# A change to a kernel

A Trainium2 kernel in raw Bass. Each change is traced through the code before it is run; then its result is given, and at the end why.

## The inputs

The reference program's inputs, by name, type and shape:

~~~text
x: float32 [2, 256, 256]
ctx_768: float32 [2, 4096, 192]
mask_BxS_bf1: bool [2, 256]
mask_BxS2_bf1: bool [2, 4096]
L0_xattn_Wq: float32 [256, 256]
L0_xattn_bq: float32 [256]
L0_xattn_Wk: float32 [192, 256]
L0_xattn_bk: float32 [256]
L0_xattn_Wv: float32 [192, 256]
L0_xattn_bv: float32 [256]
L0_xattn_Wo: float32 [256, 256]
L0_xattn_bo: float32 [256]
L0_attn_Uq: float32 [8, 32, 32]
L0_attn_Vq: float32 [8, 32, 32]
L0_attn_bq: float32 [8, 32]
L0_attn_Uk: float32 [8, 32, 32]
L0_attn_Vk: float32 [8, 32, 32]
L0_attn_bk: float32 [8, 32]
L0_attn_Uv: float32 [8, 32, 32]
L0_attn_Vv: float32 [8, 32, 32]
L0_attn_bv: float32 [8, 32]
L0_ffn_gate_w: float32 [16, 256]
L0_ffn_w1: float32 [16, 256, 128]
L0_ffn_w3: float32 [16, 256, 128]
L0_ffn_w2: float32 [16, 128, 256]
L1_xattn_Wq: float32 [256, 128]
L1_xattn_Wk: float32 [192, 128]
L1_xattn_Wv: float32 [192, 256]
L1_xattn_W_film_in: float32 [256, 512]
L1_xattn_b_film_in: float32 [512]
L1_xattn_W_film_out: float32 [256, 512]
L1_xattn_b_film_out: float32 [512]
L1_xattn_g_norm_in: float32 [256]
L1_xattn_b_norm_in: float32 [256]
L1_xattn_g_norm_out: float32 [256]
L1_xattn_b_norm_out: float32 [256]
L1_xattn_g_ffn: float32 [256]
L1_xattn_b_ffn: float32 [256]
L1_xattn_W1: float32 [256, 1024]
L1_xattn_b1: float32 [1024]
L1_xattn_W2: float32 [1024, 256]
L1_xattn_b2: float32 [256]
L1_xattn_log_dt: float32 [256]
L1_xattn_A_re: float32 [256, 64]
L1_xattn_A_im: float32 [256, 64]
L1_xattn_C_re: float32 [256, 64]
L1_xattn_C_im: float32 [256, 64]
L1_xattn_D_skip: float32 [256]
L1_xattn_mod_gate: float32 []
L1_attn_W_Q: float32 [8, 256, 32]
L1_attn_W_K: float32 [8, 256, 32]
L1_attn_W_V: float32 [8, 256, 32]
L1_attn_W_G: float32 [256, 256]
L1_attn_W_O: float32 [256, 256]
L1_attn_gn_weight: float32 [256]
L1_attn_gn_bias: float32 [256]
L1_ffn_W: float32 [32, 256, 256]
L1_ffn_b: float32 [32, 256]
L1_ffn_ids: int32 [8]
L1_ffn_weights: float32 [8]
~~~

## The kernel

This version passes the check below. Parts that the changes do not touch are left out, as marked.

~~~python
import math
import numpy as np
import concourse.bass as bass
from concourse import mybir
F32 = mybir.dt.float32
BF16 = mybir.dt.bfloat16
F32R = mybir.dt.float32r
I32 = mybir.dt.int32
U8 = mybir.dt.uint8
BYTES = {F32: 4, F32R: 4, BF16: 2, I32: 4, U8: 1}
ALU = mybir.AluOpType
ACT = mybir.ActivationFunctionType
AX = mybir.AxisListType
P = 128
D = 256
DC = 192
DCM = DC - P
NB = 2
S = 256
T = NB * S
NT = T // P
S2 = 4096
H0, D0 = 16, 16
BLK = 512
# ... lines 25 to 33 left out
EPS = 1e-5
class Flag:
    def __init__(self, sem, base):
        self.sem, self.base, self.n = sem, base, 0
    def up(self, ins, by=1):
        self.n += by
        return ins.then_inc(self.sem, by)
    def at(self, n):
        return self.sem, self.base + n
class Steps:
    def __init__(self, eng, own):
        self.eng, self.own, self.last = eng, own, None
    def do(self, ins, flag=None):
        flag = flag or self.own
        flag.up(ins)
        self.last = flag
    def wait(self):
        if self.last:
            self.eng.wait_ge(*self.last.at(self.last.n))
    def then(self, ins, flag=None):
        self.do(ins, flag)
        self.wait()
# ... lines 56 to 71 left out
def build(nc, ins, out):
    pe, act, dve, pool, sp = nc.tensor, nc.scalar, nc.vector, nc.gpsimd, nc.sync
# ... lines 74 to 76 left out
    def sb(name, shape, dt=F32):
        size = -(-math.prod(shape[1:]) * BYTES[dt] // 32) * 32
        spot[0] += size
        assert spot[0] <= END, (name, spot[0] - END)
        return nc.alloc_sbuf_tensor_at(name, shape, dt, offset=spot[0] - size)
    def phase_begins(at=None):
        marks.append(spot[0])
        spot[0] = spot[0] if at is None else at
        flags.append([])
    def phase_ends():
        nc.all_engine_barrier()
        spot[0] = marks.pop()
        idle.extend((f.sem, f.base + f.n) for f in flags.pop())
    def flag(name):
        f = Flag(*idle.pop(0)) if idle else Flag(nc.alloc_semaphore(name), 0)
        flags[-1].append(f)
        return f
    def run(*programs):
        with nc.allow_non_contiguous_dma(reason="short vectors and small transposed weights"):
            for program in programs:
                program()
    def row(name):
        return ins[name].rearrange("(a n) -> a n", a=1)
# ... lines 100 to 102 left out
    bank = nc.alloc_psum_tensor("bank", [P, 8, 512], F32)
    ident = sb("ident", [P, P])
# ... lines 105 to 108 left out
    xn = sb("xn", [P, NT, D])
    xT = sb("xT", [P, 2, T])
# ... lines 111 to 115 left out
    ln_var, ln_root, ln_made = flag("ln_var"), flag("ln_root"), flag("ln_made")
    turned, xT_made = flag("turned"), flag("xT_made")
    proj_made, x_added = flag("proj_made"), flag("x_added")
    vec = Steps(dve, flag("vec"))
# ... lines 120 to 129 left out
        ident_made.up(pool.affine_select(out=ident[:, :], in_=ident[:, :], compare_op=ALU.not_equal, fill=1.0,
                                         base=0, pattern=[[-1, P]], channel_multiplier=1))
    run(start_sync, start_pool, start_vector)
    def norm_stats(src):
        for i in range(NT):
            vec.do(dve.bn_stats(stats[:, i, :], src[:, i, :]))
        vec.wait()
        for i in range(NT):
            vec.do(dve.bn_aggr(mv[:, i, :], stats[:, i, :]))
        vec.wait()
# ... lines 140 to 146 left out
    def norm_vector(dst, src):
        norm_stats(src)
        norm_apply(dst, src)
    def norm_scalar(k):
        act.wait_ge(*ln_var.at(k + 1))
        ln_root.up(act.sqrt(rstd[:, :], rstd[:, :]))
    def turn_tensor(src, banks=(0, 1)):
        for kt in range(2):
            for i in range(NT):
                t = pe.transpose(bank[:, banks[kt], i * P:(i + 1) * P], src(i, kt), ident[:, :])
            turned.up(t)
    def turn_scalar(k, banks=(0, 1)):
        for kt in range(2):
            act.wait_ge(*turned.at(2 * k + kt + 1))
            xT_made.up(act.copy(xT[:, kt, :], bank[:, banks[kt], :]))
    def project_tensor(srcT, w, bias, first_bank):
        for i in range(NT):
            for kt in range(2):
                t = pe.matmul(bank[:, first_bank + i, 0:D], srcT[:, kt, i * P:(i + 1) * P], w[:, kt, :],
                              start=(kt == 0), stop=(kt == 1 and bias is None))
            if bias is not None:
                t = pe.matmul(bank[:, first_bank + i, 0:D], ones[0:1, 0:P], bias, start=False, stop=True)
            proj_made.up(t)
    def add_vector(k, first_bank):
        for i in range(NT):
            dve.wait_ge(*proj_made.at(NT * k + i + 1))
            vec.do(dve.tensor_tensor(x[:, i, :], bank[:, first_bank + i, 0:D], x[:, i, :], ALU.add), x_added)
    def tokens_of(a):
        return lambda i, kt: a[:, i, kt * P:(kt + 1) * P]
# ... lines 176 to 214 left out
        for dst, src in zip(wch, (are, aim)):
# ... lines 216 to 234 left out
        for k, dst in enumerate(s4_dst):
# ... lines 236 to 274 left out
    def keys_sync():
# ... lines 276 to 283 left out
        for name, at, n in WEIGHTS:
# ... lines 285 to 288 left out
        for n in range(NBLK):
# ... lines 290 to 292 left out
            cols = slice(blk * BLK, (blk + 1) * BLK)
# ... lines 294 to 418 left out
    def keys_tensor():
# ... lines 420 to 428 left out
        def turn_tokens(kt):
            if kt == 0:
                pe.wait_ge(*ln_made.at(4))
            else:
                pe.wait_ge(*xT_made.at(1))
# ... lines 434 to 436 left out
        def queries(mt):
            pe.wait_ge(*wq_in.at(32))
            pe.wait_ge(*xT_made.at(2))
# ... lines 440 to 479 left out
    G = 8
# ... lines 481 to 582 left out
    def heads_sync():
# ... lines 584 to 589 left out
        def load_keys(p, q):
            if p >= 2:
                sp.wait_ge(*st_made.at(UNITS * (p - 2) + 8 * (q + 1)))
            cols = slice(q * 1024, (q + 1) * 1024)
# ... lines 594 to 611 left out
    def heads_tensor():
        def max_step(p, u):
            at, c, qt = place[p, u], u // 2, u % 2
# ... lines 615 to 643 left out
        def scores(p, j):
            at = UNITS * p + 2 * j
            if j == 0:
                pe.wait_ge(*max_read.at(place[p, "rows"] + 1))
            if at >= 2:
                pe.wait_ge(*p_made.at(at - 1))
            for c in range(2):
                k0 = (2 * j + c) * P
                for a in range(2):
                    rows = slice(HALF_P * a, HALF_P * a + NROW)
                    t = pe.matmul(bank[:, 4 + (at + a) % 3, c * S:(c + 1) * S], ks[p % 2][rows, k0:k0 + P],
                                  qs[p % 3][rows, :], start=True, stop=True)
                    if c:
                        st_made.up(t)
        def weigh(p, g, a):
            at = UNITS * p + 4 * g
            b, h = p // (H0 // 2), 2 * p % H0 + a
            pe.wait_ge(*p_made.at(at + 3 + a))
            if g == 0 and a == 0 and p:
                pe.wait_ge(*oT_copied.at(p))
            for c in range(4):
                t = pe.matmul(bank[32 * c:32 * c + VW, 7, a * S:(a + 1) * S], V[:, b * NCH + 4 * g + c, h, :],
                              pT[:, (at + 2 * (c // 2) + a) % 8, c % 2 * S:(c % 2 + 1) * S],
                              start=(g == 0 and a == 0), stop=(g == G - 1 and a == 1))
            pv_made.up(t)
# ... lines 669 to 675 left out
        for at in range(place[1, LEAD - 1] + 1):
            pass_on(*passing[at])
        for p in range(NP_):
            for j in range(16):
# ... lines 680 to 684 left out
                if j % 2 and (p or j > 1):
                    last = G * p + j // 2 - 1
# ... lines 687 to 693 left out
        pe.wait_ge(*xT_made.at(4))
# ... lines 695 to 720 left out
    def heads_vector():
        def max_step(p, u):
            at, c, qt = place[p, u], u // 2, u % 2
# ... lines 724 to 726 left out
            if u == 15:
                dve.wait_ge(*max_read.at(at + 1))
                nmax_made.up(dve.tensor_reduce(nmax[:, :, :].rearrange("p t (a m) -> p a t m", a=2)[:, :, :, MAX_ROW],
                                               rmax[p % 2][:, :, :, :], AX.X, ALU.max, negate=True))
        def copy_rows(p):
            at = place[p, "rows"]
            dve.wait_ge(*max_made.at(at + 1))
            for a in range(2):
                r = HALF_P * a + MAX_ROW
                t = dve.tensor_copy(qs[p % 3][r:r + 1, :], bank[r:r + 1, 2 * (at % 2), 0:S])
            max_read.up(t)
        def divide(p):
# ... lines 739 to 743 left out
            den_made.up(dve.reciprocal(rden[:, :, :], o[:, :, :, D0]))
            dve.wait_ge(*den_made.at(p + 1))
            for a in range(2):
                for qt in range(2):
                    t = dve.tensor_scalar(ao[:, p, a, qt, :], o[:, a, qt, 0:D0], rden[:, a, qt:qt + 1], None, ALU.mult)
# ... lines 749 to 751 left out
        for q in range(4):
            fold_made.up(dve.tensor_copy(fold[32 * q:32 * q + 32, :], ident[0:32, 0:VW]))
# ... lines 754 to 762 left out
        for i in range(NT):
            b, qt = i // 2, i % 2
            aoc_made.up(dve.tensor_copy(aoc[:, i, :].rearrange("p (h a d) -> p h a d", h=H0 // 2, a=2),
                                        ao[:, b * H0 // 2:(b + 1) * H0 // 2, :, qt, :]))
        add_vector(0, 2)
    run(heads_sync, powers_pool, heads_vector, heads_scalar, heads_tensor)
    phase_ends()
    phase_ends()
    HA, DA = 8, 32
    phase_begins()
# ... lines 773 to 779 left out
    sA = sb("sA", [P, HA, S])
# ... lines 781 to 788 left out
    def low_sync():
        sp.wait_ge(*low_zeroed.at(6))
        low_in.up(sp.dma_start(lowbv[:, :], ins["L0_attn_bv"].rearrange("h d -> (h d)").rearrange("(a n) -> a n", a=1)), 16)
        for k, c in enumerate("qkv"):
            for h in range(HA):
                r = slice((h % 4) * DA, (h % 4 + 1) * DA)
                low_in.up(sp.dma_start(lowV[c][r, h // 4, r], ins["L0_attn_V" + c][h, :, :].rearrange("r d -> d r")), 16)
                low_in.up(sp.dma_start(lowU[c][r, h // 4, r], ins["L0_attn_U" + c][h, :, :].rearrange("d r -> r d")), 16)
            for m in range(2):
                low_in.up(sp.dma_start(lowb[:, k, m:m + 1],
                                       ins["L0_attn_b" + c][4 * m:4 * m + 4, :].rearrange("h (d a) -> (h d) a", a=1)), 16)
# ... lines 800 to 804 left out
    def low_tensor():
        def score_tile(i):
            for h in range(HA):
                r = slice((h % 4) * DA, (h % 4 + 1) * DA)
                t = pe.matmul(bank[:, h % 4, (h // 4) * S:(h // 4 + 1) * S], qk["q"][r, h // 4, i * P:(i + 1) * P],
                              qk["k"][r, h // 4, i // 2 * S:(i // 2 + 1) * S], start=True, stop=True)
            sA_scored.up(t)
        pe.wait_ge(*ln_made.at(4 * 2))
        turn_tensor(tokens_of(xn))
        pe.wait_ge(*low_in.at(16 * (1 + 3 * (2 * HA + 2))))
        pe.wait_ge(*xT_made.at(6))
        for k, c in enumerate("qkv"):
            for m in range(2):
                low_mid.up(pe.matmul(bank[:, 2 + m, :], lowV[c][:, m, :], xT[:, m, :], start=True, stop=True))
# ... lines 819 to 833 left out
        for i in range(NT):
# ... lines 835 to 838 left out
            for h in range(HA):
                for k in range(2):
                    t = pe.transpose(bank[:, 4 + h // 2, (h % 2) * S + k * P:(h % 2) * S + (k + 1) * P],
                                     sA[:, h, k * P:(k + 1) * P], ident[:, :])
# ... lines 843 to 851 left out
    def low_scalar():
        def exps(i):
# ... lines 854 to 856 left out
            for h in range(HA):
                sA_made.up(act.activation(sA[:, h, :], bank[:, h % 4, (h // 4) * S:(h // 4 + 1) * S], ACT.Exp,
                                          bias=mA[:, h:h + 1]))
        norm_scalar(1)
        turn_scalar(2)
        for k in range(3):
            for m in range(2):
                act.wait_ge(*low_mid.at(2 * k + m + 1))
                lowT_made.up(act.copy(lowT[:, m, :], bank[:, 2 + m, :]))
        act.wait_ge(*lowv_made.at(1))
        act.wait_ge(*vA_one.at(1))
        for i in range(NT):
            b, h = 6 + i // 2, (i % 2) * D
            vA_made.up(act.copy(vA[:, i, :, 0:DA], bank[:, b, h:h + D].rearrange("p (h d) -> p h d", h=HA)))
        for i in range(NT):
            exps(i)
    def low_vector():
        norm_vector(xn, x)
        dve.wait_ge(*low_in.at(16 * (1 + 3 * (2 * HA + 2))))
        for k, c in enumerate("qk"):
# ... lines 877 to 880 left out
        def maxima(i):
# ... lines 882 to 884 left out
            mA_made.up(dve.tensor_reduce(mA[:, :], bank[:, 0:4, :].rearrange("p c (a k) -> p a c k", a=2), AX.X, ALU.max,
                                         negate=True))
        maxima(0)
        for i in range(NT):
# ... lines 889 to 895 left out
            vec.then(dve.reciprocal(rA[:, :], o[:, :, DA]))
# ... lines 897 to 900 left out
        vec.wait()
    run(low_pool, low_sync, low_vector, low_scalar, low_tensor)
    phase_ends()
    NE, FI, TOP, PAD = 16, 128, 4, 4
    phase_begins()
# ... lines 906 to 919 left out
        flag(n) for n in ("gate_in", "gw_turned", "gwT_made", "lg_made", "nm_made", "prob_made", "gu_made", "gate_done",
                          "hid_done", "y_made", "y_added"))
    def moe_sync():
        gate_in.up(sp.dma_start(gwr[:, :], ins["L0_ffn_gate_w"]), 16)
        for e in range(NE):
            if e >= 4:
                sp.wait_ge(*y_made.at(e - 3))
            for k, w in enumerate((ins["L0_ffn_w1"], ins["L0_ffn_w3"])):
                w_in[e % 4].up(sp.dma_start(w13[e % 4][:, k, :, :], w[e].rearrange("(k p) i -> p k i", p=P)), 16)
            w_in[e % 4].up(sp.dma_start(w2e[e % 4][:, :], ins["L0_ffn_w2"][e]), 16)
    def moe_tensor():
        pe.wait_ge(*ln_made.at(4 * 3))
        turn_tensor(tokens_of(xn))
        pe.wait_ge(*gate_in.at(16))
        for kt in range(2):
            t = pe.transpose(bank[:, 2, kt * NE:(kt + 1) * NE], gwr[:, kt * P:(kt + 1) * P], ident[0:NE, 0:NE])
        gw_turned.up(t)
        pe.wait_ge(*gwT_made.at(1))
        pe.wait_ge(*xT_made.at(8))
        for i in range(NT):
            for kt in range(2):
                t = pe.matmul(bank[:, 3, i * NE:(i + 1) * NE], xT[:, kt, i * P:(i + 1) * P], gwT[:, kt, :],
                              start=(kt == 0), stop=(kt == 1))
        lg_made.up(t)
        def up(e):
            j = e % 2
            pe.wait_ge(*w_in[e % 4].at(48 * (e // 4 + 1)))
            if e >= 2:
                pe.wait_ge(*hid_done.at(e - 1))
            for k in range(2):
                for kt in range(2):
                    t = pe.matmul(bank[:, 2 * j + k, :], w13[e % 4][:, k, kt, :], xT[:, kt, :], start=(kt == 0), stop=(kt == 1))
            gu_made.up(t)
# ... lines 953 to 967 left out
    def moe_scalar():
        norm_scalar(2)
        turn_scalar(3)
# ... lines 971 to 978 left out
    def moe_vector():
        norm_vector(xn, x)
# ... lines 981 to 984 left out
        nm_made.up(dve.tensor_reduce(nm[:, :], lg[:, :, :], AX.X, ALU.max, negate=True))
# ... lines 986 to 988 left out
        vec.then(dve.reciprocal(den[:, :], den[:, :]))
        for i in range(NT):
            vec.do(dve.tensor_scalar(prob[:, i, 0:NE], prob[:, i, 0:NE], den[:, i:i + 1], None, ALU.mult))
        vec.wait()
        for i in range(NT):
            vec.do(dve.max(best[:, i, :], prob[:, i, :]))
        vec.wait()
        for k in range(PAD):
            vec.do(dve.memset(best[:, :, TOP + k:TOP + k + 1], -1.0 - k))
        vec.wait()
        for i in range(NT):
            vec.do(dve.match_replace(rest[:, i, :], best[:, i, :], prob[:, i, :], 0.0))
        vec.then(dve.tensor_reduce(den[:, :], best[:, :, 0:TOP], AX.X, ALU.add))
        vec.do(dve.reciprocal(den[:, :], den[:, :]))
        vec.then(dve.tensor_tensor(weight[:, :, :], prob[:, :, 0:NE], rest[:, :, 0:NE], ALU.subtract))
        for i in range(NT):
            vec.do(dve.tensor_scalar(weight[:, i, :], weight[:, i, :], den[:, i:i + 1], None, ALU.mult))
        vec.wait()
# ... lines 1007 to 1026 left out
    run(moe_sync, moe_vector, moe_scalar, moe_tensor)
    phase_ends()
    H1, D1, KTOP = 4, 32, 32
    phase_begins()
# ... lines 1031 to 1034 left out
    phase_begins()
    tabs = sb("tabs", [P, 4, 2, S])
    KT = sb("KT", [P, 2, D])
    wq1 = sb("wq1", [P, 2, P])
    m8 = sb("m8", [NB, S2], U8)
    mrow = sb("mrow", [NB, S2], BF16)
    q1f, q1r, q1p = sb("q1f", [P, T]), sb("q1r", [P, T]), sb("q1p", [P, 3, T], BF16)
    kst = sb("kst", [P, LA, 2, 32])
    mask_d = nc.dram_tensor("mask_d", [NB, S2], BF16).ap()
    q1_parts_d = nc.dram_tensor("q1_parts_d", [NB * P, 3, S], BF16).ap()
    K_d = nc.dram_tensor("K_d", [S, D], F32).ap()
# ... lines 1046 to 1049 left out
    def prep_sync():
        wq1_in.up(sp.dma_start(wq1[:, :, :], halves("L1_xattn_Wq")), 16)
        mask_in.up(sp.dma_start(m8[:, :], ins["mask_BxS2_bf1"]), 16)
        for k in range(2):
            tabs_in.up(sp.dma_start(tabs[:, k, :, :], ins["dft"][k].rearrange("(t p) n -> p t n", p=P)), 16)
        sp.wait_ge(*q1_split.at(1))
        for b in range(NB):
            q1_stored.up(sp.dma_start(q1_parts_d[b * P:(b + 1) * P, :, :], q1p[:, :, b * S:(b + 1) * S]), 16)
# ... lines 1058 to 1069 left out
    def prep_tensor():
        pe.wait_ge(*ln_made.at(4 * 4))
        turn_tensor(tokens_of(xt))
        pe.wait_ge(*wq1_in.at(16))
        pe.wait_ge(*xT_made.at(10))
        for kt in range(2):
            t = pe.matmul(bank[:, 2, :], wq1[:, kt, :], xT[:, kt, :], start=(kt == 0), stop=(kt == 1))
        q1_made.up(t)
        pe.wait_ge(*powers_made.at(1))
        for t_ in range(2):
            hs = slice(t_ * NSTATE, (t_ + 1) * NSTATE)
# ... lines 1081 to 1098 left out
    def prep_scalar():
        norm_scalar(3)
        turn_scalar(4)
        norm_scalar(4)
        act.wait_ge(*K_made.at(1))
        for q in range(4):
            rows = slice(32 * q, 32 * q + LB)
            kst_act.up(act.copy(kst[rows, :, 0, :].rearrange("p a g -> p g a"), kp[rows, 0, :, :]))
        for c in range(2):
            act.wait_ge(*Kf_made.at(c + 1))
            Kf_copied.up(act.copy(Kf[:, c, :, :].rearrange("p f d -> p (f d)"), bank[:, 4 + c, :]))
    def prep_vector():
        norm_vector(xt, x)
        vec.wait()
        norm_vector(xh, xt)
        dve.wait_ge(*q1_made.at(1))
        vec.then(dve.tensor_scalar(q1f[:, :], bank[:, 2, :], 1.0 / math.sqrt(D1), None, ALU.mult))
# ... lines 1116 to 1119 left out
        for q in range(4):
            rows = slice(32 * q, 32 * q + LB)
            kst_dve.up(dve.tensor_copy(kst[rows, :, 1, :].rearrange("p a g -> p g a"), kp[rows, 1, :, :]))
    run(prep_sync, prep_vector, prep_scalar, prep_tensor)
    phase_ends()
    phase_begins()
    NTL, NGRP = NB * 2 * H1, NB * 2
# ... lines 1127 to 1134 left out
    qA = sb("qA", [P, NB * H1, S], BF16)
    mq = sb("mq", [P, S2 // 2], BF16)
    qB = sb("qB", [P, NB * H1, S], BF16)
    pick = [sb(f"pick{r}", [P, P], BF16) for r in range(2 * NB)]
# ... lines 1139 to 1148 left out
    over_i = [sb(f"over_i{j}", [1, 1], I32) for j in range(2)]
# ... lines 1150 to 1153 left out
    aT = [xT[:, j, :].rearrange("p (c q) -> p c q", c=4) for j in range(2)]
    c0 = xn[:, :, 0:DC]
    tm8 = sb("tm8", [P, NT], U8)
    tmask = sb("tmask", [P, NT])
    ctxn_d = ins["ctx_768"].rearrange("b (c p) d -> b p c d", p=P)
# ... lines 1159 to 1185 left out
    def best_sync():
        def load_keys(b, h):
# ... lines 1188 to 1190 left out
            for s, part in enumerate((0, 1, 2, 0)):
# ... lines 1192 to 1194 left out
        mask1_in.up(sp.dma_start(mq[0:2 * NB, :], mask_d.rearrange("b (a n) -> (b a) n", a=2)), 16)
        qd = q1_parts_d.rearrange("(m d) s q -> d m s q", d=D1)
        for s, part in enumerate((0, 0, 0, 2)):
# ... lines 1198 to 1202 left out
        tm_in.up(sp.dma_start(tm8[:, :], ins["mask_BxS_bf1"].rearrange("b (t p) -> p (b t)", p=P)), 16)
        next_keys = {2: 0, 4: 1, 7: 2, 10: 3}
        for at in range(NQ * NGRP):
# ... lines 1206 to 1210 left out
    def best_tensor():
        def piece(t, k, nth, cut):
            b, qt, h = t // 8, t // H1 % 2, t % H1
            q = slice(qt * P, (qt + 1) * P)
# ... lines 1215 to 1217 left out
            keys = [slice((2 * k + c) * 512, (2 * k + c + 1) * 512) for c in range(2)]
# ... lines 1219 to 1241 left out
        def turn_quad(grp, n):
# ... lines 1243 to 1250 left out
            for c in range(4):
                k0 = (4 * n + c) * P
                m = pe.transpose(bank[:, 6, c * P:(c + 1) * P], total[grp % 3][:, k0:k0 + P], ident[:, :])
# ... lines 1254 to 1264 left out
        pe.wait_ge(*consts_made.at(2 * NB + 1))
# ... lines 1266 to 1288 left out
        for k, (lo, n) in enumerate(((0, P), (P, DCM))):
            for i in range(NT):
                if k == 0:
                    pe.wait_ge(*c0_masked.at(i + 1))
                m = pe.transpose(bank[0:n, 4 + k, i * P:(i + 1) * P], c0[:, i, lo:lo + n], ident[:, :])
            c0_turned.up(m)
    def best_scalar():
        def copy_scores(t, k):
# ... lines 1297 to 1303 left out
            s_taken.up(act.copy(home(t)[:, k * 1024:(k + 1) * 1024], bank[:, b0:b0 + 2, :].rearrange("p c n -> p (c n)")))
# ... lines 1305 to 1316 left out
        def mark_below(t, k):
            if t:
                act.wait_ge(*s_made.at(nth_cut(t - 1, k) + 1))
            part = slice(k * 1024, (k + 1) * 1024)
# ... lines 1321 to 1330 left out
        def copy_quad(grp, n):
# ... lines 1332 to 1335 left out
            aT_made.up(act.copy(xT[:, at % 2, :], bank[:, 6, :]))
        act.preload_act_table_set("natural_log_exp_and_others")
# ... lines 1338 to 1357 left out
        for k, n in enumerate((P, DCM)):
            act.wait_ge(*c0_turned.at(k + 1))
            c0T_made.up(act.copy(c0T[k][:, :], bank[0:n, 4 + k, :]))
    def best_vector():
# ... lines 1362 to 1366 left out
        def take8(dst, src, left, done):
            dve.wait_ge(*done.at(done.n))
            done.up(dve.max(dst, src))
            dve.wait_ge(*done.at(done.n))
            done.up(dve.match_replace(left, dst, src, LOW))
        def rounds(t):
# ... lines 1373 to 1378 left out
            dve.tensor_reduce(worst[:, :], cand[:, :, 7], AX.X, ALU.max)
# ... lines 1380 to 1405 left out
        def add_late(t, k):
            part = slice(k * 1024, (k + 1) * 1024)
# ... lines 1408 to 1420 left out
        for r in range(2 * NB):
            consts_made.up(dve.tensor_copy(pick[r][:, :], identb[:, r:r + 1].to_broadcast([P, P])))
# ... lines 1423 to 1440 left out
    def best_pool():
# ... lines 1442 to 1444 left out
        for t in range(LATE):
# ... lines 1446 to 1448 left out
            for k in range(4):
                part = slice(k * 1024, (k + 1) * 1024)
# ... lines 1451 to 1454 left out
    run(best_sync, best_pool, best_vector, best_scalar, best_tensor)
    phase_ends()
# ... lines 1457 to 1459 left out
    phase_begins()
    tabs = sb("film_tabs", [P, 4, 2, S])
# ... lines 1462 to 1472 left out
    Xf = sb("Xf", [P, 2, 2, NB, D])
    Yf = sb("Yf", [P, 2, 2, NB, D])
    tmpf = sb("tmpf", [P, NB, D])
    xt2 = sb("xt2", [P, NT, D])
    ffh = sb("ffh", [P, MT, T])
    VEC = {n: vecs[:, k, :] for k, n in enumerate(NAMES)}
# ... lines 1479 to 1483 left out
    def film_sync():
        film_in.up(sp.dma_start(wv1[:, :], ins["L1_xattn_Wv"][0:P, :]), 16)
        film_in.up(sp.dma_start(wv2[:, :], ins["L1_xattn_Wv"][P:DC, :]), 16)
        film_in.up(sp.dma_start(mgate[:, :], ins["L1_xattn_mod_gate"].rearrange("(a n) -> a n", a=1).to_broadcast([P, 1])), 16)
        for k, n in enumerate(("in", "out")):
            film_in.up(sp.dma_start(film[:, k, :, :], halves("L1_xattn_W_film_" + n)), 16)
            film_in.up(sp.dma_start(bfilm[:, k, :], row("L1_xattn_b_film_" + n)), 16)
        for k in range(4):
            film_tabs_in.up(sp.dma_start(tabs[:, k, :, :], ins["dft"][k].rearrange("(t p) n -> p t n", p=P)), 16)
        for k, n in enumerate(NAMES):
            vecs_in.up(sp.dma_start(vecs[:, k, :], row("L1_xattn_" + n).to_broadcast([P, D])), 16)
        ff_in.up(sp.dma_start(W1[:, :, :], halves("L1_xattn_W1")), 16)
        ff_in.up(sp.dma_start(W2[:, :, :], halves("L1_xattn_W2")), 16)
        ff_in.up(sp.dma_start(b2[:, :], row("L1_xattn_b2")), 16)
        ff_in.up(sp.dma_start(b1[:, :], ins["L1_xattn_b1"].rearrange("(k p) -> p k", p=P)), 16)
    def film_tensor():
# ... lines 1500 to 1504 left out
        for k in range(2):
            if k:
                pe.wait_ge(*mod_copied.at(NT))
            for i in range(NT):
                for kt in range(2):
                    pe.matmul(bank[:, 4 + i, :], ctT[:, kt, i * P:(i + 1) * P], film[:, k, kt, :], start=(kt == 0), stop=False)
                mod_made.up(pe.matmul(bank[:, 4 + i, :], ones[0:1, 0:P], bfilm[0:1, k, :], start=False, stop=True))
        xhv = xh[:, :, :].rearrange("p (b t) d -> p t b d", b=NB)
# ... lines 1513 to 1521 left out
        for nt in range(2):
            for k, (c, ft) in enumerate(((0, 0), (0, 1), (1, 0), (1, 1))):
# ... lines 1524 to 1527 left out
        turn_tensor(tokens_of(xh), banks=(2, 3))
        pe.wait_ge(*ff_in.at(64))
        pe.wait_ge(*xT_made.at(12))
        for m in range(MT):
            if m >= 2:
                pe.wait_ge(*ffh_made.at(m - 1))
            for kt in range(2):
                t = pe.matmul(bank[:, 2 + m % 2, :], W1[:, kt, m * P:(m + 1) * P], xT[:, kt, :], start=(kt == 0), stop=(kt == 1))
# ... lines 1536 to 1542 left out
    def film_scalar():
        for m in range(2):
            act.wait_ge(*ct_made.at(m + 1))
            ctT_made.up(act.copy(ctT[:, m, :], bank[:, m, :]))
# ... lines 1547 to 1551 left out
        for c in range(2):
            for ft in range(2):
                act.wait_ge(*Xf_made.at(2 * c + ft + 1))
                Xf_copied.up(act.copy(Xf[:, c, ft, :, :].rearrange("p b d -> p (b d)"), bank[:, c * 2 + ft, :]))
        norm_scalar(5)
        turn_scalar(5, banks=(2, 3))
# ... lines 1558 to 1561 left out
        norm_scalar(6)
    def film_vector():
        def affine(dst, src, g, b, i):
            vec.then(dve.tensor_tensor(dst[:, i, :], src[:, i, :], VEC[g], ALU.mult))
            vec.then(dve.tensor_tensor(dst[:, i, :], dst[:, i, :], VEC[b], ALU.add))
        def modulate(dst, k, i):
            vec.then(dve.scalar_tensor_tensor(dst[:, i, :], mod[:, k, i, 0:D], 1.0, dst[:, i, :], ALU.add, ALU.mult))
            vec.then(dve.tensor_tensor(dst[:, i, :], dst[:, i, :], mod[:, k, i, D:2 * D], ALU.add))
# ... lines 1570 to 1576 left out
        for ft in range(2):
            kb = [Kf[:, c, ft:ft + 1, :].to_broadcast([P, NB, D]) for c in range(2)]
            Xc, Xs = (Xf[:, c, ft, :, :] for c in range(2))
            for c, (a0, a1, op) in enumerate(((kb[0], kb[1], ALU.subtract), (kb[1], kb[0], ALU.add))):
                vec.then(dve.tensor_tensor(Yf[:, c, ft, :, :], Xc, a0, ALU.mult))
                vec.then(dve.tensor_tensor(tmpf[:, :, :], Xs, a1, ALU.mult))
                vec.then(dve.tensor_tensor(Yf[:, c, ft, :, :], Yf[:, c, ft, :, :], tmpf[:, :, :], op), Yf_made)
        dve.wait_ge(*y_back.at(1))
        for i in range(NT):
            b, nt = i // 2, i % 2
            vec.then(dve.tensor_tensor(xh[:, i, :], xh[:, i, :], VEC["D_skip"], ALU.mult))
            vec.then(dve.tensor_tensor(xh[:, i, :], bank[:, nt, b * D:(b + 1) * D], xh[:, i, :], ALU.add))
            modulate(xh, 1, i)
            vec.then(dve.tensor_tensor(xt2[:, i, :], xh[:, i, :], xt[:, i, :], ALU.add))
        norm_vector(xh, xt2)
        vec.wait()
        for i in range(NT):
            vec.then(dve.tensor_tensor(xh[:, i, :], xh[:, i, :], VEC["g_ffn"], ALU.mult))
            vec.then(dve.tensor_tensor(xh[:, i, :], xh[:, i, :], VEC["b_ffn"], ALU.add), hf_made)
        for i in range(NT):
            dve.wait_ge(*ff_down.at(i + 1))
            vec.then(dve.tensor_tensor(xt2[:, i, :], bank[:, 4 + i, 0:D], xt2[:, i, :], ALU.add))
        dve.wait_ge(*xT_made.at(12))
        norm_vector(xh, xt2)
        vec.wait()
        for i in range(NT):
            affine(xh, xh, "g_norm_out", "b_norm_out", i)
            vec.then(dve.tensor_tensor(x[:, i, :], x[:, i, :], xh[:, i, :], ALU.add))
    run(film_sync, film_vector, film_scalar, film_tensor)
# ... lines 1606 to 1611 stand in the diff
    rtab = sb("rtab", [P, 4, 2, S])
    rmask = sb("rmask", [P, 3, P])
    gnv = sb("gnv", [P, 2, D])
    qkr = {c: sb(f"qkr_{c}", [P, 2, T]) for c in "QK"}
# ... lines 1616 to 1629 stand in the diff
    def ret_sync():
        for c in "QKV":
            for k in range(2):
                ret_in.up(sp.dma_start(wr_[c][:, k, :].rearrange("p (h e) -> p h e", h=HR),
                                       ins["L1_attn_W_" + c][:, k * P:(k + 1) * P, :].rearrange("h p e -> p h e")), 16)
        for c in "GO":
            ret_in.up(sp.dma_start(wr_[c][:, :, :], halves("L1_attn_W_" + c)), 16)
        for k in range(4):
# ... lines 1638 to 1649 stand in the diff
        pe.wait_ge(*ret_in.at(16 * NRET))
        pe.wait_ge(*swapped.at(4))
        pe.wait_ge(*xT_made.at(14))
        for n, c in enumerate("QK"):
            for m in range(2):
                if n:
                    pe.wait_ge(*rot_done.at(m + 1))
                for k, w in enumerate((wr_[c], wsw[c])):
                    for kt in range(2):
                        t = pe.matmul(bank[:, 2 * m + k, :], w[:, kt, m * P:(m + 1) * P], xT[:, kt, :],
                                      start=(kt == 0), stop=(kt == 1))
                rot_made.up(t)
        for i in range(NT):
            for k, c in enumerate("VG"):
                for kt in range(2):
# ... lines 1665 to 1694 stand in the diff
        for i in range(NT):
# ... lines 1696 to 1709 stand in the diff
            for par in range(2):
                swapped.up(dve.tensor_copy(wsw[c][:, :, :].rearrange("p k (e two) -> p (k e) two", two=2)[:, :, par],
                                           wr_[c][:, :, :].rearrange("p k (e two) -> p (k e) two", two=2)[:, :, 1 - par]))
        for n, c in enumerate("QK"):
            for m in range(2):
                dve.wait_ge(*rot_made.at(2 * n + m + 1))
                ctab, stab = (rtab[:, 2 * n + k, m:m + 1, :].to_broadcast([P, NB, S]) for k in range(2))
                turned_q, raw_c, raw_s, part = (a.rearrange("p (b s) -> p b s", b=NB) for a in (
                    qkr[c][:, m, :], bank[:, 2 * m, :], bank[:, 2 * m + 1, :], rtmp[:, :]))
# ... lines 1719 to 1805 stand in the diff
    from concourse.bass_utils import run_bass_kernel_spmd as _run
    nc = _bacc.Bacc("TRN2", target_bir_lowering=False, num_devices=1)
    arrays, aps = {}, {}
    for name in inputs:
        a = _np.ascontiguousarray(inputs[name])
        if a.shape == ():
            a = a.reshape(1)
        if a.dtype == _np.bool_:
            a = a.view(_np.uint8)
        arrays["in_" + name] = a
        aps[name] = nc.dram_tensor("in_" + name, a.shape, mybir.dt.from_np(a.dtype), kind="ExternalInput").ap()
    for name, a in constants().items():
        arrays["in_" + name] = a
        aps[name] = nc.dram_tensor("in_" + name, a.shape, mybir.dt.from_np(a.dtype), kind="ExternalInput").ap()
    out = nc.dram_tensor("out_x", (NB, S, D), F32, kind="ExternalOutput").ap()
    build(nc, aps, out)
    r = _run(nc, [arrays], core_ids=[0])
    return r.results[0]["out_x"]
~~~

## The check

Each version is built for the chip and then run in the instruction-level simulator with its race detector on. The run must end, and the outputs must be finite and agree with the reference within bounds. A version can fail by a data race, a semaphore race, a deadlock, NaN or inf, wrong values, a read of memory that it has not written, or a refusal by the build. The simulator fills memory that was never written with NaN and refuses most reads of bytes that still belong to an earlier tile.

## Change 1, to the kernel above

~~~diff
--- before.py
+++ after.py
@@ -1606,6 +1606,8 @@
     phase_ends()
     phase_ends()
     HR, DR = 8, 32
+    NQD = 2 * NB
+    KA = 8
     phase_begins()
     wr_ = {c: sb(f"wr_{c}", [P, 2, D]) for c in "QKVGO"}
     wsw = {c: sb(f"wsw_{c}", [P, 2, D]) for c in "QK"}
@@ -1616,14 +1618,24 @@
     rtmp = sb("rtmp", [P, T])
     vr = sb("vr", [P, NT, D])
     gr = sb("gr", [P, NT, D])
-    sR = [sb(f"sR{j}", [P, 3, P]) for j in range(2)]
+    gnw, gnb = sb("gnw", [P, NT, D]), sb("gnb", [P, NT, D])
+    sR = [sb(f"sR{j}", [P, 4, 3, P]) for j in range(2)]
     yr = sb("yr", [P, NT, HR, DR])
-    gm, gv = sb("gm", [P, NT * HR]), sb("gv", [P, NT * HR])
-    ysq = sb("ysq", [P, NT * HR, DR])
+    gm, gv = sb("gm", [P, NT, HR]), sb("gv", [P, NT, HR])
+    ysq = sb("ysq", [P, 2 * HR, DR])
+    ids = sb("ids", [1, KA], I32)
+    wts = sb("wts", [P, KA])
+    wsel = sb("wsel", [P, KA, 2, D])
+    bsel = sb("bsel", [1, KA, D])
+    wmix = sb("wmix", [P, 2, D])
+    wmT = sb("wmT", [P, 2, D])
+    bmix = sb("bmix", [1, D])
     ret_in, rmask_one, rmask_made, swapped, rot_made, rot_done, vg_made, vg_copied = (flag(n) for n in (
         "ret_in", "rmask_one", "rmask_made", "swapped", "rot_made", "rot_done", "vg_made", "vg_copied"))
-    r_scored, r_masked, r_weighed, yr_copied, gv_made, gv_root, yr_made = (flag(n) for n in (
-        "r_scored", "r_masked", "r_weighed", "yr_copied", "gv_made", "gv_root", "yr_made"))
+    r_scored, r_masked, r_weighed, yr_copied, gv_made, gv_root, yr_made, gn_made = (flag(n) for n in (
+        "r_scored", "r_masked", "r_weighed", "yr_copied", "gv_made", "gv_root", "yr_made", "gn_made"))
+    ids_in, wsel_in, mixed, mix_turned, wmT_made, stored = (flag(n) for n in (
+        "ids_in", "wsel_in", "mixed", "mix_turned", "wmT_made", "stored"))
     NRET = 6 + 2 + 4 + 2
     def flat(a, i):
         return a[:, i, :, :].rearrange("p h d -> p (h d)")
@@ -1638,12 +1650,27 @@
             ret_in.up(sp.dma_start(rtab[:, k, :, :], ins["rotary"][k].rearrange("(t p) n -> p t n", p=P)), 16)
         for k, n in enumerate(("weight", "bias")):
             ret_in.up(sp.dma_start(gnv[:, k, :], row("L1_attn_gn_" + n).to_broadcast([P, D])), 16)
+        ids_in.up(sp.dma_start(ids[:, :], row("L1_ffn_ids")), 16)
+        ids_in.up(sp.dma_start(wts[:, :], row("L1_ffn_weights").to_broadcast([P, KA])), 16)
+        sp.wait_ge(*ids_in.at(32))
+        for k in range(KA):
+            a = sp.value_load(ids[0:1, k:k + 1], min_val=0, max_val=31)
+            wsel_in.up(sp.dma_start(wsel[:, k, :, :], ins["L1_ffn_W"][bass.ds(a, 1), :, :]
+                                    .rearrange("a (t p) d -> p (a t) d", p=P)), 16)
+            wsel_in.up(sp.dma_start(bsel[:, k, :], ins["L1_ffn_b"][bass.ds(a, 1), :]), 16)
+        sp.wait_ge(*x_added.at(3 * NT))
+        stored.up(sp.dma_start(out.rearrange("b (t p) d -> p (b t) d", p=P), x[:, :, :]), 16)
+        sp.wait_ge(*stored.at(16))
     def ret_pool():
         rmask_one.up(pool.memset(rmask[:, :, :], 1.0))
         pool.wait_ge(*rmask_one.at(1))
         for k in (0, 2):
             rmask_made.up(pool.affine_select(out=rmask[:, k, :], in_=rmask[:, k, :], compare_op=ALU.is_ge, fill=0.0, base=0,
                                              pattern=[[1, P]], channel_multiplier=-1))
+        pool.wait_ge(*ret_in.at(16 * NRET))
+        pool.wait_ge(*vg_copied.at(2 * NT))
+        for k, dst in enumerate((gnw, gnb)):
+            gn_made.up(pool.tensor_tensor(dst[:, :, :], gr[:, :, :], gnv[:, k:k + 1, :].to_broadcast([P, NT, D]), ALU.mult))
     def ret_tensor():
         pe.wait_ge(*ln_made.at(4 * 8))
         turn_tensor(tokens_of(xn))
@@ -1665,30 +1692,49 @@
                     t = pe.matmul(bank[:, 4 + i, k * D:(k + 1) * D], xT[:, kt, i * P:(i + 1) * P], wr_[c][:, kt, :],
                                   start=(kt == 0), stop=(kt == 1))
             vg_made.up(t)
+        def scores(n):
+            b, m = n // 2, n % 2
+            if n:
+                pe.wait_ge(*r_masked.at(n))
+            for lo, w, at in ((0, 2 * P, 0), (P, P, 2 * P)):
+                for h in range(4):
+                    r = slice(h * DR, (h + 1) * DR)
+                    t = pe.matmul(bank[:, h, at:at + w], qkr["K"][r, m, b * S + lo:b * S + lo + P],
+                                  qkr["Q"][r, m, b * S + lo:b * S + lo + w], start=True, stop=True)
+            r_scored.up(t)
+        def weigh(n):
+            b, m = n // 2, n % 2
+            pe.wait_ge(*r_masked.at(n + 1))
+            for h in range(4):
+                cols = slice((4 * m + h) * DR, (4 * m + h + 1) * DR)
+                s = sR[n % 2]
+                vv = [vr[:, b * 2 + kt, cols] for kt in range(2)]
+                o = [bank[:, 4 + 2 * b + qt, cols] for qt in range(2)]
+                pe.matmul(o[0], s[:, h, 0, :], vv[0], start=True, stop=True)
+                pe.matmul(o[1], s[:, h, 1, :], vv[0], start=True, stop=False)
+                t = pe.matmul(o[1], s[:, h, 2, :], vv[1], start=False, stop=True)
+            r_weighed.up(t)
         pe.wait_ge(*rot_done.at(4))
+        scores(0)
         pe.wait_ge(*vg_copied.at(2 * NT))
-        for b in range(NB):
-            for h in range(HR):
-                n, j = b * HR + h, h % 2
-                if n >= 2:
-                    pe.wait_ge(*r_masked.at(n - 1))
-                rs = slice((h % 4) * DR, (h % 4 + 1) * DR)
-                def kq(c, lo, w):
-                    return qkr[c][rs, h // 4, b * S + lo:b * S + lo + w]
-                pe.matmul(bank[:, j, 0:2 * P], kq("K", 0, P), kq("Q", 0, 2 * P), start=True, stop=True)
-                r_scored.up(pe.matmul(bank[:, j, 2 * P:3 * P], kq("K", P, P), kq("Q", P, P), start=True, stop=True))
-                pe.wait_ge(*r_masked.at(n + 1))
-                if b and h == 0:
-                    pe.wait_ge(*yr_copied.at(2))
-                vv = [vr[:, b * 2 + kt, h * DR:(h + 1) * DR] for kt in range(2)]
-                o = [bank[:, 2 + qt, h * DR:(h + 1) * DR] for qt in range(2)]
-                pe.matmul(o[0], sR[j][:, 0, :], vv[0], start=True, stop=True)
-                pe.matmul(o[1], sR[j][:, 1, :], vv[0], start=True, stop=False)
-                r_weighed.up(pe.matmul(o[1], sR[j][:, 2, :], vv[1], start=False, stop=True))
-        pe.wait_ge(*yr_made.at(NT))
+        for n in range(NQD):
+            if n + 1 < NQD:
+                scores(n + 1)
+            weigh(n)
+        pe.wait_ge(*mixed.at(1))
+        for kt in range(2):
+            for ot in range(2):
+                t = pe.transpose(bank[:, 2 + kt, ot * P:(ot + 1) * P], wmix[:, ot, kt * P:(kt + 1) * P], ident[:, :])
+            mix_turned.up(t)
+        pe.wait_ge(*yr_made.at(NB))
         turn_tensor(lambda i, kt: flat(yr, i)[:, kt * P:(kt + 1) * P])
         pe.wait_ge(*xT_made.at(16))
         project_tensor(xT, wr_["O"], None, 4)
+        pe.wait_ge(*ln_made.at(4 * 9))
+        turn_tensor(tokens_of(xn))
+        pe.wait_ge(*wmT_made.at(2))
+        pe.wait_ge(*xT_made.at(18))
+        project_tensor(xT, wmT, bmix[0:1, :], 4)
     def ret_scalar():
         norm_scalar(7)
         turn_scalar(6)
@@ -1696,14 +1742,32 @@
             act.wait_ge(*vg_made.at(i + 1))
             vg_copied.up(act.copy(vr[:, i, :], bank[:, 4 + i, 0:D]))
             vg_copied.up(act.activation(gr[:, i, :], bank[:, 4 + i, D:2 * D], ACT.Silu))
+        act.preload_act_table_set("sqrt_and_others")
         for b in range(NB):
-            act.wait_ge(*r_weighed.at(HR * (b + 1)))
-            for qt in range(2):
-                yr_copied.up(act.copy(flat(yr, b * 2 + qt), bank[:, 2 + qt, 0:D]))
-        act.wait_ge(*gv_made.at(1))
-        gv_root.up(act.sqrt(gv[:, :], gv[:, :]))
+            act.wait_ge(*r_weighed.at(2 * (b + 1)))
+            yr_copied.up(act.copy(yr[:, 2 * b:2 * b + 2, :, :].rearrange("p t h d -> p t (h d)"), bank[:, 4 + 2 * b:6 + 2 * b, 0:D]))
+            act.wait_ge(*gv_made.at(b + 1))
+            gv_root.up(act.sqrt(gv[:, 2 * b:2 * b + 2, :], gv[:, 2 * b:2 * b + 2, :]))
+        for kt in range(2):
+            act.wait_ge(*mix_turned.at(kt + 1))
+            wmT_made.up(act.copy(wmT[:, kt, :], bank[:, 2 + kt, 0:D]))
         turn_scalar(7)
+        norm_scalar(8)
+        turn_scalar(8)
     def ret_vector():
+        wm = wmix[:, :, :].rearrange("p t d -> p (t d)")
+        def mix():
+            dve.wait_ge(*wsel_in.at(16 * 2 * KA))
+            vec.then(dve.tensor_scalar(wm, wsel[:, 0, :, :].rearrange("p t d -> p (t d)"), wts[:, 0:1], None, ALU.mult))
+            vec.then(dve.tensor_scalar(bmix[:, :], bsel[:, 0, :], wts[0:1, 0:1], None, ALU.mult))
+            for k in range(1, KA):
+                last = mixed if k == KA - 1 else None
+                vec.then(dve.scalar_tensor_tensor(wm, wsel[:, k, :, :].rearrange("p t d -> p (t d)"), wts[:, k:k + 1], wm,
+                                                  ALU.mult, ALU.add))
+                vec.then(dve.scalar_tensor_tensor(bmix[:, :], bsel[:, k, :], wts[0:1, k:k + 1], bmix[:, :],
+                                                  ALU.mult, ALU.add), last)
+                if k in (3, 5):
+                    yield
         norm_vector(xn, x)
         dve.wait_ge(*ret_in.at(16 * NRET))
         for c in "QK":
@@ -1719,87 +1783,40 @@
                 vec.then(dve.tensor_tensor(turned_q, raw_c, ctab, ALU.mult))
                 vec.then(dve.tensor_tensor(part, raw_s, stab, ALU.mult))
                 vec.then(dve.tensor_tensor(qkr[c][:, m, :], qkr[c][:, m, :], rtmp[:, :], ALU.add), rot_done)
+        mixing = mix()
         dve.wait_ge(*rmask_made.at(2))
-        for n in range(NB * HR):
-            j = n % 2
+        for n in range(NQD):
             dve.wait_ge(*r_scored.at(n + 1))
             if n >= 2:
                 dve.wait_ge(*r_weighed.at(n - 1))
-            r_masked.up(dve.tensor_tensor(sR[j][:, :, :].rearrange("p c q -> p (c q)"), bank[:, j, 0:3 * P],
-                                          rmask[:, :, :].rearrange("p c q -> p (c q)"), ALU.mult))
-        y3 = yr[:, :, :, :].rearrange("p t h d -> p (t h) d")
-        def per_head(a):
-            return a[:, :].rearrange("p (n a) -> p n a", a=1).to_broadcast([P, NT * HR, DR])
-        dve.wait_ge(*yr_copied.at(4))
-        vec.then(dve.tensor_reduce(gm[:, :], y3, AX.X, ALU.add))
-        vec.then(dve.tensor_scalar(gm[:, :], gm[:, :], 1.0 / DR, None, ALU.mult))
-        vec.then(dve.tensor_tensor(y3, y3, per_head(gm), ALU.subtract))
-        vec.then(dve.tensor_tensor(ysq[:, :, :], y3, y3, ALU.mult))
-        vec.then(dve.tensor_reduce(gv[:, :], ysq[:, :, :], AX.X, ALU.add))
-        gv_made.up(dve.tensor_scalar(gv[:, :], gv[:, :], 1.0 / DR, EPS, ALU.mult, ALU.add))
-        dve.wait_ge(*gv_root.at(1))
-        vec.then(dve.reciprocal(gv[:, :], gv[:, :]))
-        vec.then(dve.tensor_tensor(y3, y3, per_head(gv), ALU.mult))
-        for i in range(NT):
-            vec.then(dve.tensor_tensor(flat(yr, i), flat(yr, i), gnv[:, 0, :], ALU.mult))
-            vec.then(dve.tensor_tensor(flat(yr, i), flat(yr, i), gnv[:, 1, :], ALU.add))
-            vec.then(dve.tensor_tensor(flat(yr, i), flat(yr, i), gr[:, i, :], ALU.mult), yr_made)
+            r_masked.up(dve.tensor_tensor(sR[n % 2][:, :, :, :].rearrange("p h c q -> p h (c q)"), bank[:, 0:4, 0:3 * P],
+                                          rmask[:, :, :].rearrange("p (a c) q -> p a (c q)", a=1).to_broadcast([P, 4, 3 * P]),
+                                          ALU.mult))
+            next(mixing, None)
+        def per_head(a, b):
+            return a[:, 2 * b:2 * b + 2, :].rearrange("p t (h a) -> p (t h) a", a=1).to_broadcast([P, 2 * HR, DR])
+        for b in range(NB):
+            y3 = yr[:, 2 * b:2 * b + 2, :, :].rearrange("p t h d -> p (t h) d")
+            y2 = yr[:, 2 * b:2 * b + 2, :, :].rearrange("p t h d -> p t (h d)")
+            m2, v2 = (a[:, 2 * b:2 * b + 2, :].rearrange("p t h -> p (t h)") for a in (gm, gv))
+            dve.wait_ge(*yr_copied.at(b + 1))
+            vec.then(dve.tensor_reduce(m2, y3, AX.X, ALU.add))
+            vec.then(dve.tensor_scalar(m2, m2, 1.0 / DR, None, ALU.mult))
+            vec.then(dve.tensor_tensor(y3, y3, per_head(gm, b), ALU.subtract))
+            vec.then(dve.tensor_tensor(ysq[:, :, :], y3, y3, ALU.mult))
+            vec.then(dve.tensor_reduce(v2, ysq[:, :, :], AX.X, ALU.add))
+            gv_made.up(dve.tensor_scalar(v2, v2, 1.0 / DR, EPS, ALU.mult, ALU.add))
+            if b == 0:
+                dve.wait_ge(*gn_made.at(2))
+            dve.wait_ge(*gv_root.at(b + 1))
+            vec.then(dve.reciprocal(v2, v2))
+            vec.then(dve.tensor_tensor(y3, y3, per_head(gv, b), ALU.mult))
+            vec.then(dve.tensor_tensor(y2, y2, gnw[:, 2 * b:2 * b + 2, :], ALU.mult))
+            vec.then(dve.tensor_tensor(y2, y2, gnb[:, 2 * b:2 * b + 2, :], ALU.add), yr_made)
         add_vector(1, 4)
+        norm_vector(xn, x)
+        add_vector(2, 4)
     run(ret_sync, ret_pool, ret_vector, ret_scalar, ret_tensor)
-    phase_ends()
-    KA = 8
-    phase_begins()
-    ids = sb("ids", [1, KA], I32)
-    wts = sb("wts", [P, KA])
-    wsel = sb("wsel", [P, KA, 2, D])
-    bsel = sb("bsel", [1, KA, D])
-    wmix = sb("wmix", [P, 2, D])
-    wmT = sb("wmT", [P, 2, D])
-    bmix = sb("bmix", [1, D])
-    ids_in, wsel_in, mixed, mix_turned, wmT_made, stored = (flag(n) for n in (
-        "ids_in", "wsel_in", "mixed", "mix_turned", "wmT_made", "stored"))
-    def adapt_sync():
-        ids_in.up(sp.dma_start(ids[:, :], row("L1_ffn_ids")), 16)
-        ids_in.up(sp.dma_start(wts[:, :], row("L1_ffn_weights").to_broadcast([P, KA])), 16)
-        sp.wait_ge(*ids_in.at(32))
-        for k in range(KA):
-            a = sp.value_load(ids[0:1, k:k + 1], min_val=0, max_val=31)
-            wsel_in.up(sp.dma_start(wsel[:, k, :, :], ins["L1_ffn_W"][bass.ds(a, 1), :, :]
-                                    .rearrange("a (t p) d -> p (a t) d", p=P)), 16)
-            wsel_in.up(sp.dma_start(bsel[:, k, :], ins["L1_ffn_b"][bass.ds(a, 1), :]), 16)
-        sp.wait_ge(*x_added.at(3 * NT))
-        stored.up(sp.dma_start(out.rearrange("b (t p) d -> p (b t) d", p=P), x[:, :, :]), 16)
-        sp.wait_ge(*stored.at(16))
-    def adapt_tensor():
-        pe.wait_ge(*ln_made.at(4 * 9))
-        turn_tensor(tokens_of(xn))
-        pe.wait_ge(*mixed.at(1))
-        for kt in range(2):
-            for ot in range(2):
-                t = pe.transpose(bank[:, 2 + kt, ot * P:(ot + 1) * P], wmix[:, ot, kt * P:(kt + 1) * P], ident[:, :])
-            mix_turned.up(t)
-        pe.wait_ge(*wmT_made.at(2))
-        pe.wait_ge(*xT_made.at(18))
-        project_tensor(xT, wmT, bmix[0:1, :], 4)
-    def adapt_scalar():
-        norm_scalar(8)
-        turn_scalar(8)
-        for kt in range(2):
-            act.wait_ge(*mix_turned.at(kt + 1))
-            wmT_made.up(act.copy(wmT[:, kt, :], bank[:, 2 + kt, 0:D]))
-    def adapt_vector():
-        wm = wmix[:, :, :].rearrange("p t d -> p (t d)")
-        norm_vector(xn, x)
-        dve.wait_ge(*wsel_in.at(16 * 2 * KA))
-        vec.then(dve.tensor_scalar(wm, wsel[:, 0, :, :].rearrange("p t d -> p (t d)"), wts[:, 0:1], None, ALU.mult))
-        vec.then(dve.tensor_scalar(bmix[:, :], bsel[:, 0, :], wts[0:1, 0:1], None, ALU.mult))
-        for k in range(1, KA):
-            last = mixed if k == KA - 1 else None
-            vec.then(dve.scalar_tensor_tensor(wm, wsel[:, k, :, :].rearrange("p t d -> p (t d)"), wts[:, k:k + 1], wm,
-                                              ALU.mult, ALU.add))
-            vec.then(dve.scalar_tensor_tensor(bmix[:, :], bsel[:, k, :], wts[0:1, k:k + 1], bmix[:, :], ALU.mult, ALU.add), last)
-        add_vector(2, 4)
-    run(adapt_sync, adapt_vector, adapt_scalar, adapt_tensor)
 def kernel(**inputs):
     import numpy as _np
     import concourse.bacc as _bacc
~~~

### Trace

1. The hunks in order.
 - `NQD = 4` is added and `KA = 8` moves ahead of the phase.
 - Allocation: adds `gnw`, `gnb`, a four-head `sR`, a halved `ysq`, 3-D `gm`/`gv`, and the adapter buffers `ids` to `bmix`, plus `gn_made` and six adapter flags.
 - `ret_sync` gains the adapter loads and the final store; `ret_pool` gains two products into `gnw`/`gnb`.
 - `ret_tensor`: scores in banks 0-3, outputs in banks 4-7, the mix transposes in banks 2-3, then the adapter projection in banks 4-7.
 - `ret_scalar`: per-batch copy and root, `wmT`, `norm_scalar(8)`, `turn_scalar(8)`.
 - `ret_vector`: the generator `mix`, quad masking, per-batch group norm, then `add_vector(1, 4)`, `norm_vector(xn, x)`, `add_vector(2, 4)`.
 - The adapter phase goes, and with it `phase_ends()`, which calls `nc.all_engine_barrier()`.

2. Space. Per partition in bytes: `wr_` 10240, `wsw` 4096, `rtab` 8192, `qkr` 8192, `gnw` and `gnb` 8192, `sR` 12288, `wsel` 16384, `bsel` 8192. The remainder (`rmask`, `gnv`, `rtmp`, `vr`, `gr`, `yr`, `ysq`, `wmix`, `wmT`, `bmix` and small ones) is about 25 KiB. The phase comes to about 100 KiB. The base buffers are partly left out, so no total is formed; against the 208 KiB the Trainium skill's SBUF page calls usable, nothing is near an edge.

3. Scores and masks. `scores(0)` follows `pe.wait_ge(*rot_done.at(4))`, so the vector reads of banks 0-3 are finished. Head h uses rows 32h to 32h+31 and writes bank h only, so different row tiles never share a bank. Each bank receives columns 0:256, then 256:384, both `start=True` with no open accumulation.
 Trip n=0: `scores(1)` waits `r_masked` 1, then `weigh(0)` waits 1. Trip n=2: `scores(3)` waits 3, `weigh(2)` waits 3. Last: `weigh(3)` waits 4. Vector masking n=2 waits `r_scored` 3 and `r_weighed` 1, which frees `sR[0]`; n=3 waits `r_weighed` 2. The mask operand is [128,4,384], as are the PSUM read and the output, with only one PSUM tensor input. These counts agree.

4. Output banks. Could `weigh` overwrite V/G results in banks 4-7? `pe.wait_ge(*vg_copied.at(2 * NT))` waits 8, the number of scalar reads, before any `weigh`. In `o[1]` the accumulating pair is adjacent, so no other `start=True` intervenes in its bank. Scalar copies banks 4-5 after `r_weighed` 2 while the PE goes on in banks 6-7. The next PE write to banks 4-7 comes behind `yr_made.at(NB)`, and vector has by then waited for `yr_copied` 2. No bank conflict.

5. The mix generator. `next` at n=0 runs through k=3 and yields; n=1 runs to k=5; n=2 finishes k=7 and raises `mixed`; n=3 receives `None`. The wait is 16*2*8 = 256, matching sixteen loads at 16. `wm` and `bmix` are updated through `vec.then`, so each step waits for the one before. PE writes banks 2-3 for the transpose after `r_masked` 4, and scalar copies each after its `mix_turned` count. `wmT` and `bmix` are thus written before `project_tensor` reads them.

6. Group norm. Pool reads `gr` and `gnv` after `vg_copied` 8 and all of `ret_in`, in SBUF only. Vector waits `gn_made` 2 before reading `gnw`/`gnb`. Per b, `gv_made` is b+1, then the scalar root, then `gv_root` b+1. The second use of `ysq` follows completed `vec.then` steps. y*(w*g) + bias*g equals the former (y*w+bias)*g.
 `yr_made` totals 2, as the PE waits.

7. Cycles. PE waits `mixed`, vector waits only loads and scores; vector waits `gv_root` 2, and scalar reaches it after `r_weighed` 4, already issued before PE's `mixed` wait. Scalar then takes `mix_turned`, then `turned` 15 and 16. No engine waits on a later step of its own waiter. SP waits `x_added` 12, which is three calls of four adds. No deadlock.

8. The second norm, where the removed barrier stood. The new neighbours are
 `add_vector(1, 4)` / `norm_vector(xn, x)`.
 `add_vector` does `vec.do(dve.tensor_tensor(x[:, i, :], bank[...], x[:, i, :], ALU.add), x_added)`: it raises `x_added` to 5, 6, 7, 8 and never waits on it. `dve.wait_ge(*proj_made.at(NT * k + i + 1))` orders against PE and what PE had waited for, and PE had not waited for these adds.
 `norm_vector` calls `norm_stats` first, whose opening instruction is `vec.do(dve.bn_stats(stats[:, i, :], src[:, i, :]))` with `src` = `x`. Its first `vec.wait()` stands after the four `bn_stats`.
 Does any wait on `x_added` lie between? `Steps.do` only increments and sets `last`; `bn_stats` then replaces `last` with the `vec` flag. No wait is found.

9. Does vector issue order supply it? The Trainium skill's Vector engine page states that the drain between vector instructions does not make a same-engine read-after-write safe and that a semaphore is the ordering to use, though it also notes one intervening operation removed the staleness it measured. Here three instructions lie between the write of `x[:, 3, :]` and its `bn_stats`, so values could come out right; still, no semaphore orders the pair.
 The kernel treats such pairs as needing waits: `norm_vector(xt, x)`, `vec.wait()`, `norm_vector(xh, xt)` in `prep_vector`, and `dve.wait_ge(*den_made.at(p + 1))` after vector's own reciprocal. Before the change, the barrier of `phase_ends()` stood between the add and the norm. The suspicion holds: four unordered write/read pairs on `x`.

10. Remaining places. `xn` is rewritten after its earlier PE transposes, which precede the `rot_made` matmuls that vector waited for. `turn_scalar(8)` rewrites `xT` after `turned` 17 and 18, behind the first projection on PE. The second projection waits `ln_made` 36. `add_vector(2, 4)` rewrites `x` only after `proj_made`, which follows that norm.

11. Weighing. Banks, counts, shapes and waits close everywhere except at the seam of the merged phases. There `bn_stats` reads `x` that `add_vector(1, 4)` wrote on the same engine, with no wait on `x_added`. This is missing on every schedule, so the forecast is a reported data race on `x`. The remaining doubt is whether the detector accepts vector program order.

Verdict before the run: it fails with a data race (chance of passing: 9 in 100).

### Result

The version failed with a data race.

~~~text
RaceCondition: Single-core race (core 0)
READ(x_53) without proper synchronization with prior op WRITE(x_53) which is DVE instruction #1735, but this READ is only synchronized with DVE instructions through #1734.
Prior Instruction I-15118 : DVE TensorTensor wait:S[proj_made]>=5 out=[dt.float32@x_53_set:[[1024, 128], [1, 256]]] in=[dt.float32@bank_set+2048:[[4096, 128], [1, 256]], dt.float32@x_53_set:[[1024, 128], [1, 256]]] op=AluOpType.add  update:S[x_added]++1
Current Instruction I-15125 : DVE BNStats out=[dt.float32@stats_56_set:[[24, 128], [1, 6]]] in=[dt.float32@x_53_set:[[1024, 128], [1, 256]]]  update:S[vec]++1
~~~

## Trying a fix

Step 8 found this fault, and step 9 held it open. WRITE I-15118, DVE #1735, waiting on proj_made>=5, is the i=0 add of add_vector(1, 4). READ I-15125 is the first BNStats, synchronized only through #1734. A wait for x_added 8 must stand between them.

~~~diff
--- before.py
+++ after.py
@@ -1815,4 +1815,5 @@
             vec.then(dve.tensor_tensor(y2, y2, gnb[:, 2 * b:2 * b + 2, :], ALU.add), yr_made)
         add_vector(1, 4)
+        vec.wait()
         norm_vector(xn, x)
         add_vector(2, 4)
~~~

After add_vector(1, 4), vec.last is x_added with count 8, so vec.wait() covers all four adds before any bn_stats reads x. The adds depend only on proj_made 5 to 8, which PE raises before it waits for ln_made 36, so no deadlock arises. The last add_vector follows proj_made of the second projection and needs no more. The remaining risk is a fault in the merged phase that the race hid, perhaps in left-out lines. Chance of passing: 90 in 100.

The patched version passed the check.

The run confirms that the wait closes the reported race and that none was hidden behind it; the patched version was not run on a chip. The patch cures the fault at its seam, and the merge stays whole. Two phrases before the run are wrong. Step 9 had not "held it open", since it ends that "The suspicion holds". The reported pair alone did not need "A wait for x_added 8": `x_added` 5 orders it, and 8 is the count that orders all four adds.

## Why change 1 failed

The deciding rule comes from the message: a READ must be "synchronized with" the prior DVE WRITE, so Vector program order alone is not enough. The Trainium skill's Vector engine page also says that the drain between operations does not make a same-engine read-after-write safe. Before the change, `nc.all_engine_barrier()` in `phase_ends()` ordered these lines.

Chip harm is unclear (not run). Three Vector instructions stand between each add and its `bn_stats`, and the page reports that one intervening operation removed the staleness it measured. That is a measurement, not a guarantee.

The trace in hindsight. The forecast before the change's run was right. Step 8 decided it, and step 9 supplied the removed barrier and the three intervening instructions; the recount agrees for every i.

Step 7 is false at "vector waits only loads and scores": before `mixed` rises at n=2, vector also waits `rmask_made` 2 and `r_weighed` 1. `weigh(0)` is issued before PE's `mixed` wait, so no cycle follows.

The result settles step 11's doubt: the detector does not accept Vector program order here. The patched version differs only by `vec.wait()`, so the counts and banks of steps 3 to 7 passed the check. Step 2 left the full space total open because base buffers are left out; the patched version's build settles it.

To carry over. When two phases are merged and the barrier between them goes, list each buffer that both touch and at least one of them writes, and each PSUM bank that both touch, same-engine pairs included, and find what now orders each pair. For a Vector read of what Vector wrote, that is a semaphore wait or an explicit drain.
